# Wavelet convolution block with batch norm, 3x3 median and 1x1 mix

A Trainium2 kernel in raw Bass, and a series of changes to it. Each change is traced through the code, then its result is given.

Five engine queues run side by side in one block, ordered only by semaphores. SP loads the images into `z`. Pool and Vector form sums and differences of pixel pairs in `y`, TensorE applies `w1` into `one_ps`, and Scalar and Vector turn the result into four bands in `z`, which get the first batch norm. TensorE then accumulates the 3x3 products per unit in `conv_ps` before and after two seeding steps on Vector, and Scalar copies each unit to `y` with its sums. Vector takes 3x3 medians with `one_ps` as scratch, and after the second batch norm the median is mixed through `w2` and added to the normalized map.

## The inputs

The reference program's inputs, by name, type and shape:

~~~text
x: float32 [16, 128, 32, 32]
L0_conv_conv_w: float32 [128, 128]
L0_conv_bn_gamma: float32 [128]
L0_conv_bn_beta: float32 [128]
L0_conv_convW_w: float32 [128, 256, 3, 3]
L0_conv_convW_b: float32 [128]
L0_conv_bnW_gamma: float32 [128]
L0_conv_bnW_beta: float32 [128]
L1_conv_W: float32 [128, 128]
L1_conv_b: float32 [128]
~~~

## The kernel

This version passes the check below.

~~~python
import concourse.bass as bass
from concourse import mybir
from contextlib import ExitStack
def wavelet_conv_median_kernel(nc, x, w1_t, w3_t, w2_t, vectors, out):
    fp32 = mybir.dt.float32
    ALU = mybir.AluOpType
    ACT = mybir.ActivationFunctionType
    IMAGES, CH, H, W = x.shape
    PIX = H * W
    HALF = PIX // 2
    BANDS = 4
    BAND = PIX // BANDS
    DIAG = BANDS - 1
    BANK = 512
    BH, BW = H // 2, W // 2
    KY = KX = 3
    PITCH = W + 1
    COLS = H * PITCH + 1
    ROWS = H + 1
    EPS = 1e-5
    LOW = -1.0e30
    PAIRS = IMAGES // 2
    R_HALF, X_HALF = 0, 1
    WARM_UP, KEEP_WARM = 8, 30
    FILLS = {n: 1 for n in range(10, 16)}
    PRE = (4, 5)
    BY_DVE = (0, 2)
    BY_POOL = tuple(n for n in range(IMAGES) if n not in BY_DVE)
    SUMMED = (3, 6, 9, 12)
    OWN = [n for n in range(IMAGES) if n not in SUMMED]
    BN3_AT, FINISH_AT = 7, (16, 19, 22, 25, 28, 31, 34, 37, 40)
    HALVED = (0, 1, IMAGES - 2, IMAGES - 1)
    UNITS = [(n, row, rows) for n in range(IMAGES)
             for row, rows in (((0, H // 2), (H // 2, H // 2)) if n in HALVED else ((0, H),))]
    PARTS_ALL = 2 * len(UNITS)
    def last_unit(n):
        return max(u for u, unit in enumerate(UNITS) if unit[0] == n)
    x_img = x.rearrange("n c h w -> c n (h w)")
    out_img = out.rearrange("n c h w -> c n (h w)")
    ctx = ExitStack()
    with ctx:
        def sb(name, shape, dt=fp32):
            return ctx.enter_context(nc.sbuf_tensor(name, shape, dt))
        def sem(name):
            return ctx.enter_context(nc.semaphore(name))
        def at(ap, off, dims):
            return bass.AP(ap.tensor, ap.offset + off, [list(ap.ap[0])] + [list(d) for d in dims])
        y = sb("y", [CH, (IMAGES * ROWS + 1) * W])
        z = sb("z", [CH, IMAGES, PIX])
        raw = [sb(f"raw{k}", [CH, PIX]) for k in range(2)]
        xu03 = [sb(f"xu03_{k}", [CH, PIX]) for k in range(2)]
        ru12 = [sb(f"ru12_{k}", [CH, PIX]) for k in range(2)]
        ru03 = [sb(f"ru03_{k}", [CH, PIX]) for k in range(2)]
        UP = BW + 1
        ODD = H * UP
        eo = sb("eo", [CH, 2 * H * UP + 1])
        wt = sb("wt", [CH, 2 * KY * KX * CH])
        v1 = sb("v1", [CH, 2 * KY * CH])
        w1 = sb("w1", [CH, CH])
        w2 = sb("w2", [CH, CH])
        unit = sb("unit", [CH, CH])
        p_kept = [sb(f"p_kept{k}", [CH, BANK]) for k in range(2)]
        sorted_cols = sb("sorted_cols", [CH, 3 * COLS])
        col_lo, col_mid, col_hi = (sorted_cols[:, k * COLS:(k + 1) * COLS] for k in range(3))
        odd_rows = [sorted_cols[:, k * HALF:(k + 1) * HALF] for k in range(2)]
        outer_taps = sorted_cols[:, PIX:PIX + 2 * KY * CH]
        unread = sorted_cols[:, PIX + 2 * KY * CH:PIX + 2 * KY * CH + PIX]
        vec = sb("vec", [CH, 6])
        g1, b1, cb3, g3, b3, cb2 = (vec[:, k:k + 1] for k in range(6))
        stats1 = sb("stats1", [CH, DIAG, PAIRS + 1, 6])
        diag_sum = sb("diag_sum", [CH, PAIRS + 1])
        diag_sq = sb("diag_sq", [CH, PAIRS + 1])
        diag_neg_shift = sb("diag_neg_shift", [CH, 1])
        diag_total, diag_sq_total, diag_off, diag_neg_off, diag_sq_mean = (
            sb(n, [CH, 1]) for n in ("diag_total", "diag_sq_total", "diag_off", "diag_neg_off", "diag_sq_mean"))
        mv1 = sb("mv1", [CH, BANDS, 2])
        bn1 = sb("bn1", [CH, 6, BANDS])
        half_bn1 = sb("half_bn1", [CH, 2])
        y_sum = sb("y_sum", [CH, PARTS_ALL])
        y_sq = sb("y_sq", [CH, PARTS_ALL])
        neg_shift = sb("neg_shift", [CH, 1])
        sgn = sb("sgn", [CH, 1])
        zeros = sb("zeros", [CH, BANK], mybir.dt.bfloat16)
        abs_g3, neg_abs_g3, signed_b, beta_bias2 = (sb(n, [CH, 1]) for n in ("abs_g3", "neg_abs_g3", "signed_b", "beta_bias2"))
        y_total, sq_total, mean3, off3, neg_off3, sq_eps3, var3, sd3, r3, newton3, scale3, neg_scale3, shift3, shift3_bias2, mid3 = (
            sb(n, [CH, 1]) for n in ("y_total", "sq_total", "mean3", "off3", "neg_off3", "sq_eps3", "var3", "sd3", "r3",
                                     "newton3", "scale3", "neg_scale3", "shift3", "shift3_bias2", "mid3"))
        conv_ps = ctx.enter_context(nc.psum_tensor("conv_ps", [CH, 2, PIX], fp32))
        one_ps = ctx.enter_context(nc.psum_tensor("one_ps", [CH, 2, PIX], fp32))
        tmp1, tmp2 = one_ps[:, 0, :], one_ps[:, 1, :]
        x_in = [sem(f"x_in{n}") for n in range(IMAGES)]
        raw_in = [sem(f"raw_in{k}") for k in range(2)]
        vec_in = sem("vec_in")
        w1_in = sem("w1_in")
        w2_in = sem("w2_in")
        w3_in = [sem(f"w3_in{k}") for k in range(2)]
        pads_set = sem("pads_set")
        w1_halved = sem("w1_halved")
        xu12_by_dve = sem("xu12_by_dve")
        xu12_by_pool = sem("xu12_by_pool")
        z_made = sem("z_made")
        odd_kept = sem("odd_kept")
        bands_made = sem("bands_made")
        diag_summed = sem("diag_summed")
        diag_shift_set = sem("diag_shift_set")
        dve_done = sem("dve_done")
        outer_summed = sem("outer_summed")
        v1_mixed = sem("v1_mixed")
        taps_mixed = sem("taps_mixed")
        x_taps_mixed = sem("x_taps_mixed")
        taps_halved = sem("taps_halved")
        pre_done = sem("pre_done")
        pre_kept = sem("pre_kept")
        pre_put = sem("pre_put")
        sgn_ready = sem("sgn_ready")
        var1_ready = sem("var1_ready")
        sd1_ready = sem("sd1_ready")
        bn1_ready = sem("bn1_ready")
        bands_normed = sem("bands_normed")
        first_pair_normed = sem("first_pair_normed")
        first_sums_made = sem("first_sums_made")
        ru12_made = sem("ru12_made")
        eo_made = sem("eo_made")
        ru03_made = sem("ru03_made")
        rows_read = sem("rows_read")
        mids_read = sem("mids_read")
        xu03_made = sem("xu03_made")
        x_edges_made = sem("x_edges_made")
        p_done = sem("p_done")
        q_done = sem("q_done")
        p_copied = sem("p_copied")
        seeded = sem("seeded")
        y_done = sem("y_done")
        y_kept = sem("y_kept")
        shift_set = sem("shift_set")
        squares_summed = sem("squares_summed")
        med_made = sem("med_made")
        var3_ready = sem("var3_ready")
        sd3_ready = sem("sd3_ready")
        bn3_ready = sem("bn3_ready")
        half_normed = sem("half_normed")
        half_ready = sem("half_ready")
        med_normed = sem("med_normed")
        x1_by_act = sem("x1_by_act")
        x1_by_pool = sem("x1_by_pool")
        warm = sem("warm")
        med_ready = sem("med_ready")
        mix_done = sem("mix_done")
        ones_set = sem("ones_set")
        unit_made = sem("unit_made")
        out_by_act = sem("out_by_act")
        out_ready = sem("out_ready")
        out_sent = sem("out_sent")
        def slot(n):
            first = n * (ROWS * W) + W
            return y[:, first:first + PIX]
        def zslot(n):
            return z[:, n, :]
        def even_rows(ap):
            return at(ap, 0, [[HALF, 2], [2 * BW, BH], [1, BW]])
        def other_rows(ap):
            return at(ap, BW, [[HALF, 2], [2 * BW, BH], [1, BW]])
        def wait_xu12(engine, n):
            if n in BY_DVE:
                engine.wait_ge(xu12_by_dve, BY_DVE.index(n) + 1)
            else:
                engine.wait_ge(xu12_by_pool, BY_POOL.index(n) + 1)
        def make_xu12(v, n):
            e, o = at(zslot(n), 0, [[2, HALF]]), at(zslot(n), 1, [[2, HALF]])
            v.tensor_tensor(slot(n)[:, 0:HALF], e, o, ALU.add)
            return v.tensor_tensor(slot(n)[:, HALF:PIX], e, o, ALU.subtract)
        def make_ru12(v, n):
            a_v = at(zslot(n), 0, [[HALF, 2], [BW, BH], [1, BW]])
            h_d = at(zslot(n), BAND, [[HALF, 2], [BW, BH], [1, BW]])
            v.tensor_tensor(even_rows(ru12[n % 2][:, :]), a_v, h_d, ALU.add)
            return v.tensor_tensor(other_rows(ru12[n % 2][:, :]), a_v, h_d, ALU.subtract)
        block = ctx.enter_context(nc.Block())
        @block.sync
        def _(sp):
            sp.dma_start(w1[:, :], w1_t).then_inc(w1_in, 16)
            w3_cols = w3_t.rearrange("c t o -> c (t o)")
            for n in range(IMAGES):
                sp.dma_start(zslot(n), x_img[:, n, :]).then_inc(x_in[n], 16)
                if n == 7:
                    sp.dma_start(vec[:, :], vectors).then_inc(vec_in, 16)
                    for half in (X_HALF, R_HALF):
                        cols = slice(half * KY * KX * CH, (half + 1) * KY * KX * CH)
                        sp.dma_start(wt[:, cols], w3_cols[:, cols]).then_inc(w3_in[half], 16)
            sp.dma_start(w2[:, :], w2_t).then_inc(w2_in, 16)
            for n in range(IMAGES):
                if n >= 2:
                    sp.wait_ge(raw_in[n % 2], 16 * (n // 2))
                    sp.wait_ge(xu03_made, n - 1)
                    sp.wait_ge(x_edges_made, n - 1)
                sp.dma_start(raw[n % 2][:, :], x_img[:, n, :]).then_inc(raw_in[n % 2], 16)
            for n in range(IMAGES - 1):
                if n in SUMMED:
                    sp.wait_ge(out_by_act, SUMMED.index(n) + 1)
                else:
                    sp.wait_ge(out_ready, OWN.index(n) + 1)
                sp.dma_start(out_img[:, n, :], slot(n)).then_inc(out_sent, 16)
            for part in range(2):
                sp.wait_ge(out_ready, len(OWN) + part)
                half = slice(part * HALF, (part + 1) * HALF)
                sp.dma_start(out_img[:, IMAGES - 1, half], slot(IMAGES - 1)[:, half]).then_inc(out_sent, 16)
            sp.wait_ge(out_sent, 16 * (IMAGES + 1))
        @block.gpsimd
        def _(pool):
            G = nc.gpsimd
            G.memset(at(y[:, :], 0, [[ROWS * W, IMAGES + 1], [1, W]]), LOW)
            G.memset(at(eo[:, :], BW, [[UP, H]]), 0.0)
            G.memset(at(eo[:, :], ODD, [[UP, H]]), 0.0).then_inc(pads_set, 1)
            def mix_taps(half, count):
                pool.wait_ge(w3_in[half], 16)
                row = [[KX * CH, KY], [1, CH]]
                left, mid, right = (at(wt[:, :], (half * KY * KX + kx) * CH, row) for kx in range(KX))
                dense = [[CH, KY], [1, CH]]
                outer = at(outer_taps, half * KY * CH, dense)
                G.tensor_tensor(outer, left, right, ALU.add).then_inc(outer_summed, 1)
                pool.wait_ge(outer_summed, count)
                G.tensor_tensor(at(v1[:, :], half * KY * CH, dense), mid, outer, ALU.add).then_inc(v1_mixed, 1)
                pool.wait_ge(v1_mixed, count)
                return G.tensor_tensor(mid, mid, outer, ALU.subtract)
            for n in BY_POOL:
                pool.wait_ge(x_in[n], 16)
                make_xu12(G, n).then_inc(xu12_by_pool, 1)
                if n == 9:
                    mix_taps(X_HALF, 1).then_inc(x_taps_mixed, 1)
            mix_taps(R_HALF, 2).then_inc(taps_mixed, 1)
            def make_xu03(n):
                k = n % 2
                pool.wait_ge(raw_in[k], 16 * (n // 2 + 1))
                if n >= 2:
                    pool.wait_ge(y_done, 2 * (last_unit(n - 2) + 1))
                r = raw[k][:, :]
                G.tensor_tensor(at(xu03[k][:, :], 1, [[BW, H], [1, BW - 1]]), at(r, 1, [[W, H], [2, BW - 1]]),
                                at(r, 3, [[W, H], [2, BW - 1]]), ALU.subtract)
                G.tensor_tensor(at(xu03[k][:, :], HALF, [[BW, H], [1, BW - 1]]), at(r, 2, [[W, H], [2, BW - 1]]),
                                at(r, 0, [[W, H], [2, BW - 1]]), ALU.subtract).then_inc(xu03_made, 1)
            def make_ru03(n):
                k = n % 2
                pool.wait_ge(ru12_made, n + 1)
                u1, u2 = (at(ru12[k][:, :], off, [[BW, H], [1, BW]]) for off in (0, HALF))
                even = at(eo[:, :], 0, [[UP, H], [1, BW]])
                right = at(eo[:, :], 1, [[UP, H], [1, BW]])
                left = at(eo[:, :], ODD, [[UP, H], [1, BW]])
                odd = at(eo[:, :], ODD + 1, [[UP, H], [1, BW]])
                if n > 0:
                    pool.wait_ge(ru03_made, n)
                G.tensor_tensor(even, u1, u2, ALU.add)
                G.tensor_tensor(odd, u1, u2, ALU.subtract).then_inc(eo_made, 1)
                pool.wait_ge(eo_made, n + 1)
                if n >= 2:
                    pool.wait_ge(rows_read, last_unit(n - 2) + 1)
                G.tensor_tensor(at(ru03[k][:, :], 0, [[BW, H], [1, BW]]), left, odd, ALU.subtract)
                G.tensor_tensor(at(ru03[k][:, :], HALF, [[BW, H], [1, BW]]), right, even, ALU.subtract).then_inc(ru03_made, 1)
            pool.wait_ge(pads_set, 1)
            for n in range(2):
                make_xu03(n)
            for n in range(2):
                make_ru03(n)
            for n in range(2, IMAGES):
                if n > 3:
                    pool.wait_ge(mids_read, last_unit(n - 3) + 1)
                pool.wait_ge(bands_normed, n + 1)
                pool.wait_ge(q_done, last_unit(n - 2) + 1)
                pool.wait_ge(ru03_made, n - 1)
                make_ru12(G, n).then_inc(ru12_made, 1)
                make_ru03(n)
                make_xu03(n)
            G.memset(unit[:, :], 1.0).then_inc(ones_set, 1)
            pool.wait_ge(ones_set, 1)
            G.affine_select(out=unit[:, :], in_=unit[:, :], pattern=[[-1, CH]], base=0, channel_multiplier=1,
                            compare_op=ALU.is_equal, fill=0.0).then_inc(unit_made, 1)
            def map_x1(n):
                G.tensor_scalar(slot(n), slot(n), scale3[:, :], shift3_bias2[:, :], ALU.mult, ALU.add).then_inc(x1_by_pool, 1)
            pool.wait_ge(bn3_ready, 1)
            for b in range(2):
                pool.wait_ge(half_normed, b + 1)
                G.memset(at(zslot(0), b * (H - 1) * W, [[W - 1, 2]]), 0.0).then_inc(half_ready, 1)
            map_x1(0)
            for n in range(1, IMAGES):
                pool.wait_ge(med_normed, n)
                G.memset(at(zslot(n), 0, [[(H - 1) * W, 2], [W - 1, 2]]), 0.0).then_inc(med_ready, 1)
                if n in OWN:
                    map_x1(n)
        @block.tensor
        def _(pe):
            def bank(u, b):
                return conv_ps[:, u % 2, b * BANK:(b + 1) * BANK]
            def through_w1(n):
                wait_xu12(pe, n)
                if n >= 2:
                    pe.wait_ge(bands_made, n - 1)
                for b in range(2):
                    mm = nc.tensor.matmul(one_ps[:, n % 2, b * BANK:(b + 1) * BANK], w1[:, :],
                                          slot(n)[:, b * BANK:(b + 1) * BANK], start=True, stop=True)
                mm.then_inc(z_made, 1)
            def taps(half, kx, ky):
                if kx is None:
                    return v1[:, (half * KY + ky) * CH:(half * KY + ky + 1) * CH]
                col = (half * KY * KX + ky * KX + kx) * CH
                return wt[:, col:col + CH]
            KY_ORDER = (1, 0, 2)
            def product(u, b, half, kx, plane, ky, start=False, stop=False, onto=False):
                n, row, rows = UNITS[u]
                dy = ky - 1
                r0, r1 = max(row, -dy), min(row + rows, H - dy)
                return nc.tensor.matmul(bank(u, b)[:, (r0 - row) * BW:(r1 - row) * BW], taps(half, kx, ky),
                                        plane[:, (r0 + dy) * BW:(r1 + dy) * BW], start=start, stop=stop, skip_group_check=onto)
            def planes(pair_of_planes):
                return pair_of_planes[:, 0:HALF], pair_of_planes[:, HALF:PIX]
            def pq_of_x(u, b, ky):
                plane = planes(slot(UNITS[u][0]))[b]
                product(u, b, X_HALF, (None, 1)[b], plane, ky, start=ky == KY_ORDER[0])
            def pq_of_r(u, b, done):
                plane = planes(ru12[UNITS[u][0] % 2][:, :])[b]
                onto = UNITS[u][0] in PRE
                for ky in KY_ORDER:
                    mm = product(u, b, R_HALF, (None, 1)[b], plane, ky, stop=ky == KY_ORDER[-1] and not onto, onto=onto)
                mm.then_inc(done, 1)
            def pq(u):
                for b, done in enumerate((p_done, q_done)):
                    pe.wait_ge(squares_summed, 2 * (u - 2) + b + 1)
                    if UNITS[u][0] in PRE:
                        pe.wait_ge(pre_put, 2 * PRE.index(UNITS[u][0]) + b + 1)
                    else:
                        for ky in KY_ORDER:
                            pq_of_x(u, b, ky)
                    if b == 0:
                        pe.wait_ge(ru12_made, UNITS[u][0] + 1)
                    pq_of_r(u, b, done)
            def outputs(u):
                n = UNITS[u][0]
                pe.wait_ge(seeded, u + 1)
                pe.wait_ge(xu03_made, n + 1)
                pe.wait_ge(x_edges_made, n + 1)
                for b in range(2):
                    for ky in KY_ORDER:
                        product(u, b, X_HALF, (0, 2)[b], planes(xu03[n % 2][:, :])[b], ky, onto=True)
                    if b == 0:
                        pe.wait_ge(ru03_made, n + 1)
                    for ky in KY_ORDER:
                        mm = product(u, b, R_HALF, (0, 2)[b], planes(ru03[n % 2][:, :])[b], ky, onto=True)
                    mm.then_inc(y_done, 1)
            pe.wait_ge(warm, 1)
            for _ in range(WARM_UP):
                nc.tensor.matmul(conv_ps[:, 0, 0:BANK], zeros[:, 0:CH], zeros[:, :], start=True, stop=True)
            pe.wait_ge(w1_halved, 1)
            early = [(u, b, ky) for u in range(2) for b in range(2) for ky in KY_ORDER]
            for n in range(IMAGES):
                through_w1(n)
                if n == min(FILLS):
                    pe.wait_ge(taps_halved, 2)
                for _ in range(FILLS.get(n, 0)):
                    pq_of_x(*early.pop(0))
            for u, b, ky in early:
                pq_of_x(u, b, ky)
            for i, n in enumerate(PRE):
                pe.wait_ge(bands_made, IMAGES - 1 + i)
                for b in range(2):
                    for ky in KY_ORDER:
                        dy = ky - 1
                        r0, r1 = max(0, -dy), min(H, H - dy)
                        mm = nc.tensor.matmul(one_ps[:, i, b * BANK + r0 * BW:b * BANK + r1 * BW], taps(X_HALF, (None, 1)[b], ky),
                                              planes(slot(n))[b][:, (r0 + dy) * BW:(r1 + dy) * BW],
                                              start=ky == KY_ORDER[0], stop=ky == KY_ORDER[-1])
                mm.then_inc(pre_done, 1)
            pe.wait_ge(taps_mixed, 1)
            pe.wait_ge(first_sums_made, 1)
            pq_of_r(0, 0, p_done)
            pe.wait_ge(ru12_made, 1)
            pq_of_r(0, 1, q_done)
            for b, done in enumerate((p_done, q_done)):
                pq_of_r(1, b, done)
            for u in range(2, len(UNITS) + 1):
                outputs(u - 2)
                if u < len(UNITS):
                    pq(u)
            outputs(len(UNITS) - 1)
            def mix(n, k):
                if n > 0:
                    pe.wait_ge(med_ready, n)
                for b in range(2):
                    if n == 0:
                        pe.wait_ge(half_ready, b + 1)
                    half = slice(b * BANK, (b + 1) * BANK)
                    mm = nc.tensor.matmul(conv_ps[:, k, half], w2[:, :], zslot(n)[:, half], start=True, stop=n in OWN)
                    if n in SUMMED:
                        pe.wait_ge(x1_by_act, SUMMED.index(n) + 1)
                        mm = nc.tensor.matmul(conv_ps[:, k, half], unit[:, :], slot(n)[:, half], start=False, stop=True)
                    if b == 1 or n == IMAGES - 1:
                        mm.then_inc(mix_done, 1)
            other = len(UNITS) % 2
            pe.wait_ge(squares_summed, PARTS_ALL - 2)
            for _ in range(KEEP_WARM):
                nc.tensor.matmul(conv_ps[:, other, 0:BANK], zeros[:, 0:CH], zeros[:, :], start=True, stop=True)
            pe.wait_ge(w2_in, 16)
            pe.wait_ge(unit_made, 1)
            pe.wait_ge(squares_summed, PARTS_ALL)
            for n in range(2):
                mix(n, n)
            for n in range(2, IMAGES):
                if n - 2 in SUMMED:
                    pe.wait_ge(out_by_act, SUMMED.index(n - 2) + 1)
                else:
                    pe.wait_ge(out_ready, OWN.index(n - 2) + 1)
                mix(n, n % 2)
        @block.scalar
        def _(act):
            S = nc.scalar
            act.wait_ge(w1_in, 16)
            S.mul(w1[:, :], w1[:, :], 0.5).then_inc(w1_halved, 1)
            def keep_odd(n):
                act.wait_ge(z_made, n + 1)
                if n >= 2:
                    act.wait_ge(bands_made, n - 1)
                S.activation(at(odd_rows[n % 2], 0, [[BAND, 2], [BW, BH], [1, BW]]), other_rows(one_ps[:, n % 2, :]),
                             ACT.Identity).then_inc(odd_kept, 1)
            def diag_sums(src, shape, group, first=False):
                total, squares = (t[:, group:group + 1] for t in (diag_sum, diag_sq))
                if not first:
                    act.wait_ge(diag_summed, 2 * group)
                S.activation(at(unread, 0, shape), src, ACT.Identity, accum_out=total).then_inc(diag_summed, 1)
                if first:
                    act.wait_ge(diag_summed, 1)
                    S.mul(diag_neg_shift[:, :], total, -1.0 / (2 * BAND)).then_inc(diag_shift_set, 1)
                    act.wait_ge(diag_shift_set, 1)
                S.activation(at(unread, HALF, shape), src, ACT.Square, bias=diag_neg_shift[:, :], accum_out=squares).then_inc(diag_summed, 1)
            def pair_diag_sums(p):
                act.wait_ge(bands_made, 2 * p + 2)
                two = z[:, 2 * p:2 * p + 2, :].rearrange("c a q -> c (a q)")
                diag_sums(at(two, DIAG * BAND, [[PIX, 2], [1, BAND]]), [[BAND, 2], [1, BAND]], p, p == 0)
            for n in range(IMAGES):
                keep_odd(n)
                if n == min(FILLS) - 1:
                    act.wait_ge(x_taps_mixed, 1)
                    mid = at(wt[:, :], (X_HALF * KY * KX + 1) * CH, [[KX * CH, KY], [1, CH]])
                    S.mul(v1[:, X_HALF * KY * CH:2 * KY * CH], v1[:, X_HALF * KY * CH:2 * KY * CH], 0.5).then_inc(taps_halved, 1)
                    S.mul(mid, mid, 0.5).then_inc(taps_halved, 1)
                if n >= 3 and n % 2:
                    pair_diag_sums((n - 3) // 2)
            for i in range(2):
                n = IMAGES - 2 + i
                act.wait_ge(bands_made, n + 1)
                diag_sums(z[:, n, DIAG * BAND:PIX], [[1, BAND]], PAIRS - 1 + i)
            def norm_bands(n):
                for b in range(BANDS):
                    band = zslot(n)[:, b * BAND:(b + 1) * BAND]
                    ins = S.activation(band, band, ACT.Relu, bias=bn1[:, 5, b:b + 1], scale=bn1[:, 4, b:b + 1])
                    if n == 0 and b == 1:
                        ins.then_inc(first_pair_normed, 1)
                ins.then_inc(bands_normed, 1)
            def x_edges(n):
                k = n % 2
                act.wait_ge(raw_in[k], 16 * (n // 2 + 1))
                if n >= 2:
                    act.wait_ge(y_done, 2 * (last_unit(n - 2) + 1))
                S.mul(at(xu03[k][:, :], 0, [[HALF + BW - 1, 2], [BW, H]]), at(raw[k][:, :], 1, [[W - 3, 2], [W, H]]),
                      -1.0).then_inc(x_edges_made, 1)
            act.wait_ge(var1_ready, 1)
            S.sqrt(bn1[:, 1, :], bn1[:, 0, :]).then_inc(sd1_ready, 1)
            for n in range(2):
                x_edges(n)
            act.wait_ge(bn1_ready, 1)
            for n in range(2):
                norm_bands(n)
            def keep_p(u):
                cols = UNITS[u][2] * BW
                act.wait_ge(p_done, u + 1)
                if u >= 2:
                    act.wait_ge(seeded, u - 1)
                S.activation(p_kept[u % 2][:, 0:cols], conv_ps[:, u % 2, 0:cols], ACT.Identity).then_inc(p_copied, 1)
            def keep_y(u, b):
                n, row, rows = UNITS[u]
                part, cols = 2 * u + b, rows * BW
                src = conv_ps[:, u % 2, b * BANK:b * BANK + cols]
                act.wait_ge(y_done, part + 1)
                S.activation(at(slot(n), row * W + b, [[2, cols]]), src, ACT.Identity, scale=sgn[:, :],
                             accum_out=y_sum[:, part:part + 1]).then_inc(y_kept, 1)
                if part == 0:
                    act.wait_ge(y_kept, 1)
                    S.mul(neg_shift[:, :], y_sum[:, 0:1], -1.0 / cols).then_inc(shift_set, 1)
                    act.wait_ge(shift_set, 1)
                S.activation(src, src, ACT.Square, bias=neg_shift[:, :], scale=sgn[:, :],
                             accum_out=y_sq[:, part:part + 1]).then_inc(squares_summed, 1)
            act.wait_ge(sgn_ready, 1)
            for u in range(2):
                keep_p(u)
            for i, n in enumerate(PRE):
                act.wait_ge(pre_done, i + 1)
                S.activation(slot(n), one_ps[:, i, :], ACT.Identity).then_inc(pre_kept, 1)
            norm_bands(2)
            def put_early(u, b):
                n = UNITS[u][0]
                act.wait_ge(pre_kept, PRE.index(n) + 1)
                act.wait_ge(squares_summed, 2 * (u - 2) + b + 1)
                S.activation(conv_ps[:, u % 2, b * BANK:(b + 1) * BANK], slot(n)[:, b * BANK:(b + 1) * BANK],
                             ACT.Identity).then_inc(pre_put, 1)
            for u in range(len(UNITS)):
                n, row, rows = UNITS[u]
                for b in range(2):
                    keep_y(u, b)
                    if u + 2 < len(UNITS) and UNITS[u + 2][0] in PRE:
                        put_early(u + 2, b)
                if u + 2 < len(UNITS):
                    keep_p(u + 2)
                if u == last_unit(n):
                    if n + 2 < IMAGES:
                        x_edges(n + 2)
                    if n + 3 < IMAGES:
                        norm_bands(n + 3)
            act.wait_ge(var3_ready, 1)
            S.sqrt(sd3[:, :], var3[:, :]).then_inc(sd3_ready, 1)
            act.wait_ge(bn3_ready, 1)
            act.wait_ge(med_made, 1)
            for b in range(2):
                half = z[:, 0, b * BANK:(b + 1) * BANK]
                S.activation(half, half, ACT.Relu, bias=shift3[:, :], scale=scale3[:, :]).then_inc(half_normed, 1)
            def norm_median(n):
                act.wait_ge(med_made, n + 1)
                S.activation(zslot(n), zslot(n), ACT.Relu, bias=shift3[:, :], scale=scale3[:, :]).then_inc(med_normed, 1)
            for n in range(1, IMAGES):
                norm_median(n)
                if n in SUMMED:
                    S.activation(slot(n), slot(n), ACT.Relu, bias=shift3[:, :], scale=scale3[:, :]).then_inc(x1_by_act, 1)
                if n - 2 in SUMMED:
                    act.wait_ge(mix_done, n - 1)
                    S.activation(slot(n - 2), conv_ps[:, n % 2, :], ACT.Identity, bias=cb2).then_inc(out_by_act, 1)
        @block.vector
        def _(dve):
            count = [0]
            def after(back=0):
                dve.wait_ge(dve_done, count[0] - back)
            def step(ins):
                count[0] += 1
                ins.then_inc(dve_done, 1)
            def chain(*args, op):
                step(op(*args))
                after()
            V = nc.vector
            V.memset(zeros[:, :], 0.0).then_inc(warm, 1)
            def split_x(n):
                dve.wait_ge(x_in[n], 16)
                make_xu12(V, n).then_inc(xu12_by_dve, 1)
            def bands(n):
                dve.wait_ge(odd_kept, n + 1)
                even = even_rows(one_ps[:, n % 2, :])
                odd = at(odd_rows[n % 2], 0, [[BAND, 2], [BW, BH], [1, BW]])
                V.tensor_tensor(at(zslot(n), 0, [[HALF, 2], [BW, BH], [1, BW]]), even, odd, ALU.add)
                V.tensor_tensor(at(zslot(n), BAND, [[HALF, 2], [BW, BH], [1, BW]]), even, odd, ALU.subtract).then_inc(bands_made, 1)
            def pair_stats(p, b):
                dve.wait_ge(bands_made, 2 * p + 2)
                two = z[:, 2 * p:2 * p + 2, :].rearrange("c a q -> c (a q)")
                step(V.bn_stats(stats1[:, b, p, :], at(two, b * BAND, [[PIX, 2], [1, BAND]])))
            def image_stats(n, group):
                dve.wait_ge(bands_made, n + 1)
                for b in range(DIAG):
                    step(V.bn_stats(stats1[:, b, group, :], z[:, n, b * BAND:(b + 1) * BAND]))
            for n in BY_DVE:
                split_x(n)
            for n in range(IMAGES):
                bands(n)
                if n == 6:
                    dve.wait_ge(vec_in, 16)
                    chain(sgn[:, :], g3, 0.0, None, ALU.is_lt, op=V.tensor_scalar)
                    V.tensor_scalar(sgn[:, :], sgn[:, :], -2.0, 1.0, ALU.mult, ALU.add).then_inc(sgn_ready, 1)
                    step(V.tensor_scalar(half_bn1[:, 0:1], g1, 0.5, None, ALU.mult))
                    step(V.tensor_scalar(half_bn1[:, 1:2], b1, 0.5, None, ALU.mult))
                if n >= 2 and n % 2 == 0:
                    pair_stats(n // 2 - 1, 0)
                    pair_stats(n // 2 - 1, 1)
                if n >= 3 and n % 2:
                    pair_stats((n - 3) // 2, 2)
            image_stats(IMAGES - 2, PAIRS - 1)
            image_stats(IMAGES - 1, PAIRS)
            after()
            def aggregate(b):
                step(V.bn_aggr(mv1[:, b, :], stats1[:, b, :, :].rearrange("c a s -> c (a s)")))
            aggregate(0)
            N1 = IMAGES * BAND
            dve.wait_ge(diag_summed, 2 * (PAIRS + 1))
            step(V.reduce_sum(diag_total[:, :], diag_sum[:, :], axis=mybir.AxisListType.X))
            step(V.reduce_sum(diag_sq_total[:, :], diag_sq[:, :], axis=mybir.AxisListType.X))
            aggregate(1)
            after(2)
            step(V.tensor_scalar(diag_off[:, :], diag_total[:, :], 1.0 / N1, diag_neg_shift[:, :], ALU.mult, ALU.add))
            step(V.tensor_scalar(diag_neg_off[:, :], diag_total[:, :], -1.0 / N1, diag_neg_shift[:, :], ALU.mult, ALU.subtract))
            step(V.tensor_scalar(mv1[:, DIAG, 0:1], diag_total[:, :], 1.0 / N1, None, ALU.mult))
            after(4)
            step(V.tensor_scalar(diag_sq_mean[:, :], diag_sq_total[:, :], 1.0 / N1, None, ALU.mult))
            aggregate(2)
            after(1)
            step(V.scalar_tensor_tensor(mv1[:, DIAG, 1:2], diag_off[:, :], diag_neg_off[:, :], diag_sq_mean[:, :], ALU.mult, ALU.add))
            after()
            V.tensor_scalar(bn1[:, 0, :], mv1[:, :, 1], EPS, None, ALU.add).then_inc(var1_ready, 1)
            var_eps, sd, rstd, t, scale1, shift1 = (bn1[:, k, :] for k in range(6))
            dve.wait_ge(var1_ready, 1)
            dve.wait_ge(sd1_ready, 1)
            chain(rstd, sd, op=V.reciprocal)
            step(V.tensor_tensor(t, rstd, rstd, ALU.mult))
            after()
            step(V.tensor_tensor(t, t, var_eps, ALU.mult))
            step(V.tensor_scalar(rstd, rstd, half_bn1[:, 0:1], None, ALU.mult))
            after(1)
            chain(t, t, -0.5, 1.5, ALU.mult, ALU.add, op=V.tensor_scalar)
            chain(scale1, rstd, t, ALU.mult, op=V.tensor_tensor)
            chain(t, mv1[:, :, 0], scale1, ALU.mult, op=V.tensor_tensor)
            V.tensor_scalar(shift1, t, -1.0, half_bn1[:, 1:2], ALU.mult, ALU.add).then_inc(bn1_ready, 1)
            dve.wait_ge(taps_mixed, 1)
            for t in (col_lo, col_mid, col_hi):
                step(V.memset(at(t, 0, [[PITCH, H + 1]]), LOW))
            for k, (normed, made) in enumerate(((first_pair_normed, first_sums_made), (bands_normed, ru12_made))):
                dve.wait_ge(normed, 1)
                upper, lower = (at(zslot(0), k * HALF + b * BAND, [[BW, BH], [1, BW]]) for b in range(2))
                rows = ru12[0][:, k * HALF:(k + 1) * HALF]
                V.tensor_tensor(at(rows, 0, [[2 * BW, BH], [1, BW]]), upper, lower, ALU.add)
                V.tensor_tensor(at(rows, BW, [[2 * BW, BH], [1, BW]]), upper, lower, ALU.subtract).then_inc(made, 1)
            dve.wait_ge(bands_normed, 2)
            make_ru12(V, 1).then_inc(ru12_made, 1)
            def seed_even(u):
                cols = UNITS[u][2] * BW
                p_bank, q_bank = (conv_ps[:, u % 2, b * BANK:b * BANK + cols] for b in range(2))
                dve.wait_ge(p_copied, u + 1)
                dve.wait_ge(q_done, u + 1)
                V.tensor_tensor(p_bank, p_kept[u % 2][:, 0:cols], q_bank, ALU.add)
            def seed_odd(u):
                cols = UNITS[u][2] * BW
                q_bank = conv_ps[:, u % 2, BANK:BANK + cols]
                V.tensor_tensor(q_bank, p_kept[u % 2][:, 0:cols], q_bank, ALU.subtract).then_inc(seeded, 1)
            def median(n, kept, pair0=0, pairs=BH, step=step, early=None, late=None):
                r0, nr = 2 * pair0, 2 * pairs
                first = n * (ROWS * W) + r0 * W
                top = y[:, first:first + (nr + 2) * W]
                dve.wait_ge(y_kept, kept)
                even = at(top, W, [[2 * W, pairs], [1, W]])
                odd = at(top, 2 * W, [[2 * W, pairs], [1, W]])
                third = at(top, 0, [[2 * W, pairs], [3 * W, 2], [1, W]])
                def sorted_rows(off):
                    return at(tmp1, off, [[W, pairs], [1, W]])
                def twice(off):
                    return at(tmp1, off, [[W, pairs], [0, 2], [1, W]])
                def cols(t):
                    return at(t, r0 * PITCH + 1, [[2 * PITCH, pairs], [PITCH, 2], [1, W]])
                def highs():
                    return at(zslot(n), r0 * W, [[W, nr], [1, W]])
                step(V.tensor_tensor(sorted_rows(0), even, odd, ALU.min))
                V.tensor_tensor(sorted_rows(HALF), even, odd, ALU.max).then_inc(rows_read, 1)
                after()
                step(V.tensor_tensor(cols(col_mid), twice(0), third, ALU.max))
                if n > 0:
                    dve.wait_ge(med_made, n)
                step(V.tensor_tensor(cols(col_lo), twice(0), third, ALU.min))
                dve.wait_ge(rows_read, kept // 2)
                step(V.tensor_tensor(cols(col_hi), twice(HALF), third, ALU.max))
                after(2)
                step(V.tensor_tensor(cols(col_mid), twice(HALF), cols(col_mid), ALU.min))
                def pair(t, k):
                    return at(t, r0 * PITCH + 1 + k, [[PITCH, nr], [2, BW]])
                def outer(t):
                    return at(t, r0 * PITCH, [[PITCH, nr], [2, BW], [3, 2]])
                def both(off):
                    return at(tmp1, off, [[BW, nr], [1, BW], [0, 2]])
                def padded(t):
                    return at(t, r0 * PITCH + 1, [[PITCH, nr], [2, BW], [1, 2]])
                def body(t):
                    return at(t, r0 * PITCH + 1, [[PITCH, nr], [1, W]])
                p1 = at(tmp1, 0, [[BW, nr], [1, BW]])
                p2 = at(tmp1, HALF, [[BW, nr], [1, BW]])
                dense3 = at(tmp2, 0, [[W, nr], [2, BW], [1, 2]])
                dense = at(tmp2, 0, [[W, nr], [1, W]])
                after(2)
                step(V.tensor_tensor(p1, pair(col_lo, 0), pair(col_lo, 1), ALU.max))
                after(1)
                step(V.tensor_tensor(p2, pair(col_hi, 0), pair(col_hi, 1), ALU.min))
                after(1)
                step(V.tensor_tensor(dense3, both(0), outer(col_lo), ALU.max))
                after(1)
                step(V.tensor_tensor(at(zslot(n), r0 * W, [[W, nr], [2, BW], [1, 2]]), both(HALF), outer(col_hi), ALU.min))
                after(1)
                step(V.tensor_tensor(p1, pair(col_mid, 0), pair(col_mid, 1), ALU.min))
                after(1)
                V.tensor_tensor(p2, pair(col_mid, 0), pair(col_mid, 1), ALU.max).then_inc(mids_read, 1)
                if early is not None:
                    seed_even(early)
                    seed_odd(early)
                after(1)
                step(V.tensor_tensor(body(col_lo), dense, highs(), ALU.min))
                dve.wait_ge(mids_read, kept // 2)
                step(V.tensor_tensor(padded(col_hi), both(HALF), outer(col_mid), ALU.min))
                after(1)
                step(V.tensor_tensor(dense, dense, highs(), ALU.max))
                after(1)
                step(V.tensor_tensor(padded(col_hi), both(0), padded(col_hi), ALU.max))
                if late is not None:
                    seed_even(late)
                after()
                step(V.tensor_tensor(dense, dense, body(col_hi), ALU.min))
                if late is not None:
                    seed_odd(late)
                after()
                return V.tensor_tensor(highs(), dense, body(col_lo), ALU.max)
            PIECES, done_pairs = [], 0
            for u, (n, row, rows) in enumerate(UNITS):
                if row == 0:
                    done_pairs = 0
                upto = BH if row + rows == H else (row + rows) // 2 - 1
                PIECES.append((n, done_pairs, upto - done_pairs, u))
                done_pairs = upto
            EARLY, LATE = {}, {}
            for u in range(2, len(UNITS)):
                before = EARLY if UNITS[u - 2][0] in HALVED or UNITS[u][0] in HALVED else LATE
                before[u - 2] = u
            last = len(UNITS) - 1
            del EARLY[last - 3], EARLY[last - 2]
            LATE[last - 4], EARLY[last - 3] = last - 1, last
            def medians(pieces, step=step):
                for n, pair0, pairs, u in pieces:
                    ins = median(n, 2 * (u + 1), pair0, pairs, step, EARLY.get(u), LATE.get(u))
                    if pair0 + pairs == BH:
                        ins.then_inc(med_made, 1)
                    else:
                        step(ins)
            for u in range(2):
                seed_even(u)
                seed_odd(u)
            dve.wait_ge(sgn_ready, 1)
            step(V.tensor_tensor(abs_g3[:, :], g3, sgn[:, :], ALU.mult))
            step(V.tensor_scalar(neg_abs_g3[:, :], g3, sgn[:, :], -1.0, ALU.mult, ALU.mult))
            step(V.tensor_tensor(signed_b[:, :], cb3, sgn[:, :], ALU.mult))
            step(V.tensor_tensor(beta_bias2[:, :], b3, cb2, ALU.add))
            dve.wait_ge(pads_set, 1)
            dve.wait_ge(pre_kept, len(PRE))
            medians(PIECES[:-3])
            def second_batch_norm():
                dve.wait_ge(squares_summed, PARTS_ALL)
                N = IMAGES * PIX
                step(V.reduce_sum(y_total[:, :], y_sum[:, :], axis=mybir.AxisListType.X))
                step(V.reduce_sum(sq_total[:, :], y_sq[:, :], axis=mybir.AxisListType.X))
                after(1)
                step(V.tensor_scalar(off3[:, :], y_total[:, :], 1.0 / N, neg_shift[:, :], ALU.mult, ALU.add))
                step(V.tensor_scalar(neg_off3[:, :], y_total[:, :], -1.0 / N, neg_shift[:, :], ALU.mult, ALU.subtract))
                after(2)
                step(V.tensor_scalar(sq_eps3[:, :], sq_total[:, :], 1.0 / N, EPS, ALU.mult, ALU.add))
                step(V.tensor_scalar(mean3[:, :], y_total[:, :], 1.0 / N, None, ALU.mult))
                after(1)
                V.scalar_tensor_tensor(var3[:, :], off3[:, :], neg_off3[:, :], sq_eps3[:, :], ALU.mult, ALU.add).then_inc(var3_ready, 1)
                after()
                chain(mid3[:, :], mean3[:, :], signed_b[:, :], signed_b[:, :], ALU.add, ALU.subtract, op=V.tensor_scalar)
                dve.wait_ge(sd3_ready, 1)
                chain(r3[:, :], sd3[:, :], op=V.reciprocal)
                dve.wait_ge(var3_ready, 1)
                chain(newton3[:, :], r3[:, :], r3[:, :], var3[:, :], ALU.mult, ALU.mult, op=V.scalar_tensor_tensor)
                chain(newton3[:, :], newton3[:, :], -0.5, 1.5, ALU.mult, ALU.add, op=V.tensor_scalar)
                step(V.scalar_tensor_tensor(neg_scale3[:, :], r3[:, :], neg_abs_g3[:, :], newton3[:, :], ALU.mult, ALU.mult))
                step(V.scalar_tensor_tensor(scale3[:, :], r3[:, :], abs_g3[:, :], newton3[:, :], ALU.mult, ALU.mult))
                after(1)
                step(V.scalar_tensor_tensor(shift3[:, :], mid3[:, :], neg_scale3[:, :], b3, ALU.mult, ALU.add))
                V.scalar_tensor_tensor(shift3_bias2[:, :], mid3[:, :], neg_scale3[:, :], beta_bias2[:, :], ALU.mult, ALU.add).then_inc(bn3_ready, 1)
            def finish(n, first=0, count=PIX, part=0):
                dve.wait_ge(x1_by_pool, OWN.index(n) + 1)
                dve.wait_ge(mix_done, n + 1 + part)
                v = slot(n)[:, first:first + count]
                V.scalar_tensor_tensor(v, v, cb2, conv_ps[:, n % 2, first:first + count], ALU.max, ALU.add).then_inc(out_ready, 1)
            place = {BN3_AT: second_batch_norm}
            for n, instruction in zip(OWN, FINISH_AT):
                place[instruction] = lambda n=n: finish(n)
            done = [0]
            def step_and_more(ins):
                step(ins)
                done[0] += 1
                if done[0] in place:
                    place.pop(done[0])()
            medians(PIECES[-3:], step_and_more)
            for instruction in sorted(place):
                place[instruction]()
            for n in OWN[len(FINISH_AT):-1]:
                finish(n)
            for part in range(2):
                finish(IMAGES - 1, part * HALF, HALF, part)
def kernel(**inputs):
    import numpy as np
    import concourse.bacc as bacc
    from concourse.bass_utils import run_bass_kernel_spmd
    nc = bacc.Bacc("TRN2", target_bir_lowering=False, num_devices=1)
    w3 = np.asarray(inputs["L0_conv_convW_w"])
    o, i = w3.shape[:2]
    half = i // 2
    w3_t = w3.reshape(o, 2, half, 9).transpose(2, 1, 3, 0).reshape(half, 18, o)
    arrays = {
        "x": inputs["x"],
        "w1_t": np.asarray(inputs["L0_conv_conv_w"]).T,
        "w3_t": w3_t,
        "w2_t": np.asarray(inputs["L1_conv_W"]).T,
        "vectors": np.stack([np.asarray(inputs[k]) for k in (
            "L0_conv_bn_gamma", "L0_conv_bn_beta", "L0_conv_convW_b", "L0_conv_bnW_gamma", "L0_conv_bnW_beta", "L1_conv_b")], axis=1),
    }
    arrays = {k: np.ascontiguousarray(v) for k, v in arrays.items()}
    aps = [nc.dram_tensor(k, v.shape, mybir.dt.from_np(v.dtype), kind="ExternalInput").ap() for k, v in arrays.items()]
    shape = arrays["x"].shape
    out = nc.dram_tensor("out", shape, mybir.dt.float32, kind="ExternalOutput").ap()
    wavelet_conv_median_kernel(nc, *aps, out)
    r = run_bass_kernel_spmd(nc, [arrays], core_ids=[0])
    return r.results[0]["out"]
~~~

## The check

Each version is built for the chip and then run in the instruction-level simulator with its race detector on. The run must end, and the outputs must be finite and agree with the reference within bounds. A version can fail by a data race (a PSUM bank conflict among them), a semaphore race, a deadlock, NaN or inf, wrong values, a read of memory that it has not written, or a refusal by the build. The simulator fills memory that was never written with NaN and refuses most reads of bytes that still belong to an earlier tile.

## Change 1, to the kernel above

~~~diff
--- before.py
+++ after.py
@@ -22,6 +22,7 @@
     PAIRS = IMAGES // 2
     R_HALF, X_HALF = 0, 1
     WARM_UP, KEEP_WARM = 8, 30
+    RING = 8
     FILLS = {n: 1 for n in range(10, 16)}
     PRE = (4, 5)
     BY_DVE = (0, 2)
@@ -51,6 +52,8 @@
         xu03 = [sb(f"xu03_{k}", [CH, PIX]) for k in range(2)]
         ru12 = [sb(f"ru12_{k}", [CH, PIX]) for k in range(2)]
         ru03 = [sb(f"ru03_{k}", [CH, PIX]) for k in range(2)]
+        ring = [raw[0], raw[1], ru03[0], ru03[1], ru12[1], ru12[0], xu03[1], xu03[0]]
+        assert len(ring) == RING
         UP = BW + 1
         ODD = H * UP
         eo = sb("eo", [CH, 2 * H * UP + 1])
@@ -88,7 +91,7 @@
         conv_ps = ctx.enter_context(nc.psum_tensor("conv_ps", [CH, 2, PIX], fp32))
         one_ps = ctx.enter_context(nc.psum_tensor("one_ps", [CH, 2, PIX], fp32))
         tmp1, tmp2 = one_ps[:, 0, :], one_ps[:, 1, :]
-        x_in = [sem(f"x_in{n}") for n in range(IMAGES)]
+        x_in = [sem(f"x_in{k}") for k in range(RING)]
         raw_in = [sem(f"raw_in{k}") for k in range(2)]
         vec_in = sem("vec_in")
         w1_in = sem("w1_in")
@@ -166,7 +169,8 @@
             else:
                 engine.wait_ge(xu12_by_pool, BY_POOL.index(n) + 1)
         def make_xu12(v, n):
-            e, o = at(zslot(n), 0, [[2, HALF]]), at(zslot(n), 1, [[2, HALF]])
+            src = ring[n % RING]
+            e, o = at(src[:, :], 0, [[2, HALF]]), at(src[:, :], 1, [[2, HALF]])
             v.tensor_tensor(slot(n)[:, 0:HALF], e, o, ALU.add)
             return v.tensor_tensor(slot(n)[:, HALF:PIX], e, o, ALU.subtract)
         def make_ru12(v, n):
@@ -179,16 +183,22 @@
         def _(sp):
             sp.dma_start(w1[:, :], w1_t).then_inc(w1_in, 16)
             w3_cols = w3_t.rearrange("c t o -> c (t o)")
-            for n in range(IMAGES):
-                sp.dma_start(zslot(n), x_img[:, n, :]).then_inc(x_in[n], 16)
-                if n == 7:
-                    sp.dma_start(vec[:, :], vectors).then_inc(vec_in, 16)
-                    for half in (X_HALF, R_HALF):
-                        cols = slice(half * KY * KX * CH, (half + 1) * KY * KX * CH)
-                        sp.dma_start(wt[:, cols], w3_cols[:, cols]).then_inc(w3_in[half], 16)
+            for n in range(RING):
+                sp.dma_start(ring[n][:, :], x_img[:, n, :]).then_inc(x_in[n], 16)
+            sp.dma_start(vec[:, :], vectors).then_inc(vec_in, 16)
+            for half in (X_HALF, R_HALF):
+                cols = slice(half * KY * KX * CH, (half + 1) * KY * KX * CH)
+                sp.dma_start(wt[:, cols], w3_cols[:, cols]).then_inc(w3_in[half], 16)
+            for n in range(RING, IMAGES):
+                sp.wait_ge(x_in[n - RING], 16)
+                wait_xu12(sp, n - RING)
+                sp.dma_start(ring[n - RING][:, :], x_img[:, n, :]).then_inc(x_in[n - RING], 16)
             sp.dma_start(w2[:, :], w2_t).then_inc(w2_in, 16)
             for n in range(IMAGES):
-                if n >= 2:
+                if n < 2:
+                    sp.wait_ge(x_in[n], 32)
+                    wait_xu12(sp, n + RING)
+                else:
                     sp.wait_ge(raw_in[n % 2], 16 * (n // 2))
                     sp.wait_ge(xu03_made, n - 1)
                     sp.wait_ge(x_edges_made, n - 1)
@@ -222,7 +232,7 @@
                 pool.wait_ge(v1_mixed, count)
                 return G.tensor_tensor(mid, mid, outer, ALU.subtract)
             for n in BY_POOL:
-                pool.wait_ge(x_in[n], 16)
+                pool.wait_ge(x_in[n % RING], 16 * (n // RING + 1))
                 make_xu12(G, n).then_inc(xu12_by_pool, 1)
                 if n == 9:
                     mix_taps(X_HALF, 1).then_inc(x_taps_mixed, 1)
@@ -230,7 +240,9 @@
             def make_xu03(n):
                 k = n % 2
                 pool.wait_ge(raw_in[k], 16 * (n // 2 + 1))
-                if n >= 2:
+                if n < 2:
+                    wait_xu12(pool, IMAGES - 1 - n)
+                else:
                     pool.wait_ge(y_done, 2 * (last_unit(n - 2) + 1))
                 r = raw[k][:, :]
                 G.tensor_tensor(at(xu03[k][:, :], 1, [[BW, H], [1, BW - 1]]), at(r, 1, [[W, H], [2, BW - 1]]),
@@ -250,7 +262,9 @@
                 G.tensor_tensor(even, u1, u2, ALU.add)
                 G.tensor_tensor(odd, u1, u2, ALU.subtract).then_inc(eo_made, 1)
                 pool.wait_ge(eo_made, n + 1)
-                if n >= 2:
+                if n < 2:
+                    wait_xu12(pool, 2 + RING + n)
+                else:
                     pool.wait_ge(rows_read, last_unit(n - 2) + 1)
                 G.tensor_tensor(at(ru03[k][:, :], 0, [[BW, H], [1, BW]]), left, odd, ALU.subtract)
                 G.tensor_tensor(at(ru03[k][:, :], HALF, [[BW, H], [1, BW]]), right, even, ALU.subtract).then_inc(ru03_made, 1)
@@ -454,7 +468,9 @@
             def x_edges(n):
                 k = n % 2
                 act.wait_ge(raw_in[k], 16 * (n // 2 + 1))
-                if n >= 2:
+                if n < 2:
+                    wait_xu12(act, IMAGES - 1 - n)
+                else:
                     act.wait_ge(y_done, 2 * (last_unit(n - 2) + 1))
                 S.mul(at(xu03[k][:, :], 0, [[HALF + BW - 1, 2], [BW, H]]), at(raw[k][:, :], 1, [[W - 3, 2], [W, H]]),
                       -1.0).then_inc(x_edges_made, 1)
~~~

The change loads the images through an eight-buffer ring made of `raw`, `ru03`, `ru12` and `xu03`, two images per buffer, instead of into `z`. Two things are to be checked: whether each second-round DMA into `ring[n - RING]` starts only after that buffer's first image has been read, and whether every first write to `ru12`, `ru03` and `xu03` as planes follows the last `make_xu12` read of that buffer.

`sp` fills `ring[0]` to `ring[7]` with images 0 to 7. Before each second-round load it runs `sp.wait_ge(x_in[n - RING], 16)` and `wait_xu12(sp, n - RING)`. The increment behind the latter sits on the second `tensor_tensor` of `make_xu12`. VectorE is strict FIFO and so is each Pool core (the Trainium skill, "TensorE: Matmul & The Clock Gate"), so both reads of the old image have ended. Pool awaits 16 for the first image of a buffer and 32 for the second; `split_x` takes only images 0 and 2, at 16.

By `n % RING`, `ru03[0]` and `ru03[1]` last hold images 10 and 11, `ru12[1]` and `ru12[0]` hold 12 and 13, `xu03[1]` and `xu03[0]` hold 14 and 15. Pool's `2 + RING + n` gives 10 and 11. `IMAGES - 1 - n`, on Pool and on Scalar, gives 15 and 14. Vector's `ru12` writes follow `bands(15)`, which needs `odd_kept` at 16. That count comes through `z_made` from TensorE after `wait_xu12(pe, 15)` and the same wait for 12 and 13. Every plane write follows the last image read.

Verdict: it passes the check.

Result: the version passed the check.

## Change 2, on top of change 1

~~~diff
--- before.py
+++ after.py
@@ -240,9 +240,7 @@
             def make_xu03(n):
                 k = n % 2
                 pool.wait_ge(raw_in[k], 16 * (n // 2 + 1))
-                if n < 2:
-                    wait_xu12(pool, IMAGES - 1 - n)
-                else:
+                if n >= 2:
                     pool.wait_ge(y_done, 2 * (last_unit(n - 2) + 1))
                 r = raw[k][:, :]
                 G.tensor_tensor(at(xu03[k][:, :], 1, [[BW, H], [1, BW - 1]]), at(r, 1, [[W, H], [2, BW - 1]]),
@@ -557,7 +555,7 @@
             V = nc.vector
             V.memset(zeros[:, :], 0.0).then_inc(warm, 1)
             def split_x(n):
-                dve.wait_ge(x_in[n], 16)
+                dve.wait_ge(x_in[n % RING], 16 * (n // RING + 1))
                 make_xu12(V, n).then_inc(xu12_by_dve, 1)
             def bands(n):
                 dve.wait_ge(odd_kept, n + 1)
@@ -626,6 +624,8 @@
             dve.wait_ge(taps_mixed, 1)
             for t in (col_lo, col_mid, col_hi):
                 step(V.memset(at(t, 0, [[PITCH, H + 1]]), LOW))
+            for n in range(2):
+                wait_xu12(dve, RING + 5 - n)
             for k, (normed, made) in enumerate(((first_pair_normed, first_sums_made), (bands_normed, ru12_made))):
                 dve.wait_ge(normed, 1)
                 upper, lower = (at(zslot(0), k * HALF + b * BAND, [[BW, BH], [1, BW]]) for b in range(2))
~~~

The change drops Pool's `wait_xu12` in `make_xu03` for the first two images, writes the `split_x` wait in ring terms, and adds two `wait_xu12` calls on the vector engine. Two things are to be checked: whether Pool's first writes to `xu03` are ordered after the `make_xu12` reads of images 15 and 14, and whether `RING + 5 - n` names the images last held in `ru12[0]` and `ru12[1]`.

`xu03[0]` is `ring[7]` and last holds image 15; `xu03[1]` is `ring[6]` and last holds image 14. Both images are in `BY_POOL`, so Pool itself reads them, before `mix_taps(R_HALF, 2)` in its queue. That call runs `pool.wait_ge(outer_summed, 2)`. The Trainium skill, "GPSIMD Engine Reference", states that a core starts an instruction after finishing its share of the one before, and that completion needs all eight cores. The wait therefore passes only when every core has finished reading images 14 and 15, and `make_xu03(0)` comes later. Scalar's edge writes in `x_edges` keep their own `wait_xu12`.

`RING + 5 - n` gives 13 and 12. 13 modulo 8 is 5, which is `ru12[0]`; 12 modulo 8 is 4, which is `ru12[1]`. The waits ask `xu12_by_pool` for 12 and 11, and Pool raises it 14 times before `taps_mixed`, which Vector has already awaited, so neither can block. In `split_x`, images 0 and 2 still give `x_in[0]` and `x_in[2]` at 16. Each buffer's last image read precedes its first plane write.

Verdict: it passes the check.

Result: the version passed the check.

## Change 3, to the kernel above

~~~diff
--- before.py
+++ after.py
@@ -88,7 +88,7 @@
         conv_ps = ctx.enter_context(nc.psum_tensor("conv_ps", [CH, 2, PIX], fp32))
         one_ps = ctx.enter_context(nc.psum_tensor("one_ps", [CH, 2, PIX], fp32))
         tmp1, tmp2 = one_ps[:, 0, :], one_ps[:, 1, :]
-        x_in = [sem(f"x_in{n}") for n in range(IMAGES)]
+        x_in = sem("x_in")
         raw_in = [sem(f"raw_in{k}") for k in range(2)]
         vec_in = sem("vec_in")
         w1_in = sem("w1_in")
@@ -180,7 +180,7 @@
             sp.dma_start(w1[:, :], w1_t).then_inc(w1_in, 16)
             w3_cols = w3_t.rearrange("c t o -> c (t o)")
             for n in range(IMAGES):
-                sp.dma_start(zslot(n), x_img[:, n, :]).then_inc(x_in[n], 16)
+                sp.dma_start(zslot(n), x_img[:, n, :]).then_inc(x_in, 16)
                 if n == 7:
                     sp.dma_start(vec[:, :], vectors).then_inc(vec_in, 16)
                     for half in (X_HALF, R_HALF):
@@ -222,7 +222,7 @@
                 pool.wait_ge(v1_mixed, count)
                 return G.tensor_tensor(mid, mid, outer, ALU.subtract)
             for n in BY_POOL:
-                pool.wait_ge(x_in[n], 16)
+                pool.wait_ge(x_in, 16 * (n + 1))
                 make_xu12(G, n).then_inc(xu12_by_pool, 1)
                 if n == 9:
                     mix_taps(X_HALF, 1).then_inc(x_taps_mixed, 1)
@@ -541,7 +541,7 @@
             V = nc.vector
             V.memset(zeros[:, :], 0.0).then_inc(warm, 1)
             def split_x(n):
-                dve.wait_ge(x_in[n], 16)
+                dve.wait_ge(x_in, 16 * (n + 1))
                 make_xu12(V, n).then_inc(xu12_by_dve, 1)
             def bands(n):
                 dve.wait_ge(odd_kept, n + 1)
~~~

The change replaces the per-image `x_in` semaphores with one semaphore that all image loads increment and that readers await at `16 * (n + 1)`. Two things are to be checked: whether `x_in` at `16 * (n + 1)` means that image `n` has wholly landed while other loads are in flight, and whether the counts awaited by Pool and `split_x` follow the order in which `sp` issues the loads.

`sp` issues all sixteen image loads with no wait among them, each ending in `.then_inc(x_in, 16)`. The Trainium skill, "DMA: Bandwidth & Descriptors", states that the 16 of one DMA is made of increments from engines that finish independently, and that with several DMAs in flight on one semaphore a later one's increments can fill an earlier one's count. `split_x(0)` waits for 16. Load 0 may have given 15 of these and a later load, which waits for no reader of image 0, the sixteenth. The wait then passes while part of `zslot(0)` is still missing, and `make_xu12` reads it.

The loop runs `n` upward, and `vec` and `wt` use their own semaphores, so `n + 1` loads total `16 * (n + 1)`. `BY_POOL` and `BY_DVE` ascend as well. The numbers follow the issue order, but issue order does not fix which load supplies an increment. Only image 15, at the full 256, has a threshold that no partial set can meet. Pool's first wait, 32 for image 1, shares the fault; `split_x(0)` heads Vector's waits. The hazard exists on the chip as well.

Verdict: it fails with a semaphore race.

Result: the version failed with a semaphore race.

~~~text
SemaphoreRace: DVE (I-1810) waits for semaphore $100 x_in >= 16, which can be met by SP (I-53) (incremented it to 16) and also by SP (I-60) (incremented it to 128): on hardware the wait may pass after either.
~~~

## Change 4, on top of change 1

~~~diff
--- before.py
+++ after.py
@@ -727,9 +727,6 @@
             for u in range(2, len(UNITS)):
                 before = EARLY if UNITS[u - 2][0] in HALVED or UNITS[u][0] in HALVED else LATE
                 before[u - 2] = u
-            last = len(UNITS) - 1
-            del EARLY[last - 3], EARLY[last - 2]
-            LATE[last - 4], EARLY[last - 3] = last - 1, last
             def medians(pieces, step=step):
                 for n, pair0, pairs, u in pieces:
                     ins = median(n, 2 * (u + 1), pair0, pairs, step, EARLY.get(u), LATE.get(u))
@@ -747,7 +744,7 @@
             step(V.tensor_tensor(beta_bias2[:, :], b3, cb2, ALU.add))
             dve.wait_ge(pads_set, 1)
             dve.wait_ge(pre_kept, len(PRE))
-            medians(PIECES[:-3])
+            medians(PIECES[:-2])
             def second_batch_norm():
                 dve.wait_ge(squares_summed, PARTS_ALL)
                 N = IMAGES * PIX
@@ -787,7 +784,7 @@
                 done[0] += 1
                 if done[0] in place:
                     place.pop(done[0])()
-            medians(PIECES[-3:], step_and_more)
+            medians(PIECES[-2:], step_and_more)
             for instruction in sorted(place):
                 place[instruction]()
             for n in OWN[len(FINISH_AT):-1]:
~~~

The change removes the special seeding positions of the last two units and starts `step_and_more` at the last two pieces instead of three. Two things are to be checked: whether `EARLY` and `LATE` still seed every unit before any median piece that waits on its `y_kept`, and whether `second_batch_norm` and each `finish`, at their new positions, wait only on work that needs no later vector instruction.

With 16 images, four of them in `HALVED`, `UNITS` has 20 entries. The loop from 2 to 19 files each `u` under key `u - 2`, so piece 16 seeds unit 18 and piece 17 seeds unit 19, both early; units 0 and 1 are seeded before the pieces. Piece `u` awaits `y_kept` at `2 * (u + 1)`, which needs `seeded` at `u + 1`, reached in piece `u - 2`. That seed waits for products that need the squares of unit `u - 2`, itself seeded before.

`PIECES[-2:]` holds pieces 18 and 19, with 16 and 15 counted steps, 31 in all. Step 7 runs `second_batch_norm`; its `squares_summed` at 40 needs unit 19, seeded in piece 17. Steps 16, 19, 22, 25, 28 and 31 finish images 0, 1, 2, 4, 5 and 7. By then `med_made` is 15. `mix` of image `n` awaits the output of image `n - 2`: an earlier `finish`, or for image 3 Scalar's `out_by_act`, which needs `mix_done` at 4. Places 34, 37 and 40 fall to `sorted(place)`, after image 15's median. No wait needs a later Vector instruction.

Verdict: it passes the check.

Result: the version passed the check.

## Change 5, on top of change 2

~~~diff
--- before.py
+++ after.py
@@ -169,8 +169,7 @@
             else:
                 engine.wait_ge(xu12_by_pool, BY_POOL.index(n) + 1)
         def make_xu12(v, n):
-            src = ring[n % RING]
-            e, o = at(src[:, :], 0, [[2, HALF]]), at(src[:, :], 1, [[2, HALF]])
+            e, o = at(zslot(n), 0, [[2, HALF]]), at(zslot(n), 1, [[2, HALF]])
             v.tensor_tensor(slot(n)[:, 0:HALF], e, o, ALU.add)
             return v.tensor_tensor(slot(n)[:, HALF:PIX], e, o, ALU.subtract)
         def make_ru12(v, n):
@@ -240,7 +239,9 @@
             def make_xu03(n):
                 k = n % 2
                 pool.wait_ge(raw_in[k], 16 * (n // 2 + 1))
-                if n >= 2:
+                if n < 2:
+                    wait_xu12(pool, IMAGES - 1 - n)
+                else:
                     pool.wait_ge(y_done, 2 * (last_unit(n - 2) + 1))
                 r = raw[k][:, :]
                 G.tensor_tensor(at(xu03[k][:, :], 1, [[BW, H], [1, BW - 1]]), at(r, 1, [[W, H], [2, BW - 1]]),
~~~

The change makes `make_xu12` take its source from `zslot(n)` instead of `ring[n % RING]`, and restores Pool's `wait_xu12` in `make_xu03` for the first two images. Two things are to be checked: whether the source that `make_xu12` reads holds image `n` once the `x_in` wait passes, and whether `IMAGES - 1 - n` names the image whose reading must end before `xu03[n]` is written.

`sp` sends every image to `ring[n]` or `ring[n - RING]`, and the `x_in` increments belong to those loads. When `split_x(0)` passes `x_in[0]` at 16, image 0 is in `ring[0]`, which is `raw[0]`. `make_xu12` then reads `zslot(0)`, and no DMA targets `z`. The first writer of that slot is `bands(0)`, which waits for `odd_kept` at 1. Scalar raises that after `z_made`, and TensorE raises `z_made` only after `wait_xu12(pe, 0)`, which `make_xu12` itself satisfies. The read therefore precedes every write of `z`. Pool meets the same gap at image 1, where `zslot(1)` is equally unwritten.

`IMAGES - 1 - n` gives 15 for `xu03[0]`, which is `ring[7]`, and 14 for `xu03[1]`, which is `ring[6]`. These are the last images loaded there, and the waits ask `xu12_by_pool` for 14 and 13, both reachable by Pool. That place is in order, but `make_xu12` no longer reads those buffers at all. The first `tensor_tensor` of `make_xu12` takes bytes that nothing has stored; on a chip, leftover SBUF contents would enter every later stage.

Verdict: it reads memory that it has not written, or goes out of bounds.

Result: the version read memory that it had not written, or went out of bounds.

~~~text
RuntimeError: Attempt to read data for sbuf tensor z (id: 7) accessed memory that's uninitialized
~~~
